# A change to a kernel

A Trainium2 kernel in raw Bass. Each change is traced through the code before it is run; then its result is given, and at the end why.

## The inputs

From the reference program:

~~~python
kernel_name = 'mk_seq_postln_d4_jaxref_r8_652be7'
~~~

The reference program's inputs, by name, type and shape:

~~~text
L0_attn_hidden_states: float32 [4, 1024, 128]
L0_attn_Wq: float32 [128, 128]
L0_attn_bq: float32 [128]
L0_attn_Wk: float32 [128, 128]
L0_attn_bk: float32 [128]
L0_attn_Wv: float32 [128, 128]
L0_attn_bv: float32 [128]
L0_attn_Wo: float32 [128, 128]
L0_attn_bo: float32 [128]
L0_attn_rel_bias: float32 [32, 16]
L0_ffn_weight: float32 [128, 128]
L0_ffn_alpha: float32 [1]
L0_ffn_bias: float32 [128]
L1_attn_W_qkv: float32 [384, 128]
L1_attn_conv_w: float32 [384, 1, 4]
L1_attn_W_z: float32 [128, 128]
L1_attn_W_b: float32 [16, 128]
L1_attn_W_a: float32 [16, 128]
L1_attn_dt_bias: float32 [16]
L1_attn_A_log: float32 [16]
L1_attn_W_out: float32 [128, 128]
L1_ffn_gate_w: float32 [128, 16]
L1_ffn_gate_b: float32 [16]
L1_ffn_shared_wg: float32 [128, 64]
L1_ffn_shared_wu: float32 [128, 64]
L1_ffn_shared_wd: float32 [64, 128]
L1_ffn_experts_wg: float32 [16, 128, 64]
L1_ffn_experts_wu: float32 [16, 128, 64]
L1_ffn_experts_wd: float32 [16, 64, 128]
L2_attn_W_attn: float32 [128, 256]
L2_attn_b_attn: float32 [256]
L2_attn_head_weights: float32 [16, 128]
L2_ffn_Wq: float32 [128, 128]
L2_ffn_bq: float32 [128]
L2_ffn_Wk: float32 [128, 128]
L2_ffn_bk: float32 [128]
L2_ffn_Wv: float32 [128, 128]
L2_ffn_bv: float32 [128]
L2_ffn_Wo: float32 [128, 128]
L2_ffn_bo: float32 [128]
L2_ffn_Wg: float32 [128, 8]
L2_ffn_bg: float32 [8]
L2_ffn_W1: float32 [8, 128, 512]
L2_ffn_b1: float32 [8, 512]
L2_ffn_W2: float32 [8, 512, 128]
L2_ffn_b2: float32 [8, 128]
L2_ffn_g1: float32 [128]
L2_ffn_be1: float32 [128]
L2_ffn_g2: float32 [128]
L2_ffn_be2: float32 [128]
L3_attn_adaptive_scale: float32 [16]
L3_attn_Wq: float32 [1024, 128]
L3_attn_bq: float32 [1024]
L3_attn_Wk: float32 [1024, 128]
L3_attn_bk: float32 [1024]
L3_attn_Wv: float32 [1024, 128]
L3_attn_bv: float32 [1024]
L3_attn_Wo: float32 [128, 1024]
L3_attn_bo: float32 [128]
L3_attn_gamma: float32 [128]
L3_attn_beta: float32 [128]
L3_ffn_Wr: float32 [128, 8]
L3_ffn_br: float32 [8]
L3_ffn_W1: float32 [8, 128, 512]
L3_ffn_b1: float32 [8, 512]
L3_ffn_W2: float32 [8, 512, 128]
L3_ffn_b2: float32 [8, 128]
~~~

## The kernel

This version passes the check below. Parts that the changes do not touch are left out, as marked.

~~~python
from contextlib import ExitStack
import numpy as np
import concourse.bass as bass
from concourse import mybir
P = 128
T = 1024
C = 128
H = 16
NT = T // P
BANK = 512
HALF = T // BANK
LN_EPS = 1e-5
# ... lines 13 to 16 left out
AX = mybir.AxisListType
SPLITS = 3
HD = C // H
STACK_QK = SPLITS * SPLITS * HD
STACK_FAR = SPLITS * NT
ROW_MAX = STACK_QK + STACK_FAR
STACK = ROW_MAX + 2
GROUP = 4
# ... lines 25 to 28 left out
    def at(self, n):
        return (self, self.start + n) if n > 0 else None
# ... lines 31 to 33 left out
    def wait(self, *marks):
        for mark in marks:
            if mark is not None and self.passed.get(mark[0], 0) < mark[1]:
                self.passed[mark[0]] = mark[1]
                self.items.append((mark[0].handle, mark[1]))
# ... lines 39 to 53 left out
class Ring:
    def __init__(self, buffers):
        self.buffers, self.done, self.at = buffers, [[] for _ in buffers], -1
    def take(self):
        self.at = (self.at + 1) % len(self.buffers)
        return self.at, self.buffers[self.at], self.done[self.at]
class Core:
    pass
class Stage:
    def __init__(self, core, name):
        self.core, self.name, self.nc, self.ctx = core, name, core.nc, ExitStack()
        self.pe, self.act, self.dve, self.pool, self.sp = (Lane() for _ in range(5))
        self.counts = []
    def sbuf(self, name, shape, dtype=F32):
        return self.ctx.enter_context(self.nc.sbuf_tensor(f"{self.name}_{name}", shape, dtype))
    def psum(self, name, n):
        return self.ctx.enter_context(self.nc.psum_tensor(f"{self.name}_{name}", [P, n, BANK], F32))
    def sem(self, name):
        count = self.core.counts.pop() if self.core.counts else self.core.new_count()
        count.start = count.value
        self.counts.append(count)
        return count
    def load(self, out, in_, count):
        return self.sp(self.nc.sync.dma_start, out, in_, sig=count, step=16)
# ... lines 78 to 97 left out
def banks4(bank):
    return bank.rearrange("p (n c) -> p n c", c=C)
def spread(ap, n):
    return ap[:, None, :].broadcast_to([ap.shape[0], n, ap.shape[1]])
# ... lines 102 to 104 left out
    def __init__(self, st, tag=""):
        self.st = st
# ... lines 107 to 115 left out
        self.last = None
    def __call__(self, src, dst, after):
        st, nc, n = self.st, self.st.nc, src.shape[1]
# ... lines 119 to 135 left out
        self.last = out
        return out
class Turn:
    def __init__(self, st, banks, tag=""):
        self.st, self.banks = st, banks
        self.turned = st.sem(f"turned{tag}")
        self.kept = st.sem(f"kept{tag}")
    def __call__(self, src, dst, after, copy_on="act"):
        st, nc = self.st, self.st.nc
        slot, bank, free = self.banks.take()
        for i in range(4):
            st.pe.wait(*after, *free, st.core.ident_ready)
            t = st.pe(nc.tensor.transpose, banks4(bank)[:, i, :], src[:, i, :], st.core.ident[:, :], sig=self.turned if i == 3 else None)
        if copy_on == "act":
            st.act.wait(t)
            kept = st.act(nc.scalar.copy, dst, bank, sig=self.kept)
        else:
            st.dve.wait(t)
            kept = st.dve(nc.vector.tensor_copy, dst, bank, sig=self.kept)
        self.banks.done[slot] = [kept]
        return kept
class Parts:
    def __init__(self, st, tag):
        self.st = st
        self.rest = st.sbuf(f"rest_{tag}", [P, T])
        self.parts = st.sbuf(f"parts_{tag}", [P, SPLITS, T], BF16)
        self.cast = st.sem(f"cast_{tag}")
        self.less = st.sem(f"less_{tag}")
        self.stored = st.sem(f"stored_{tag}")
        self.last = self.last_less = None
    def __call__(self, value, dram, after):
        st, nc = self.st, self.st.nc
        src, ready = value, after
# ... lines 169 to 180 left out
        self.last = st.load(dram.rearrange("s c t -> c s t"), self.parts[:, :, :], self.stored)
# ... lines 182 to 184 left out
    def __init__(self, st, per_unit, q_dram, k_dram, far_dram, near=None, strip=None, causal=False):
        self.st, self.q_dram, self.k_dram, self.far_dram = st, q_dram, k_dram, far_dram
        self.near, self.strip, self.causal = near, strip, causal
        self.scored, self.per_unit = st.sem("scored"), per_unit
# ... lines 189 to 191 left out
        self.loaded = [st.sem(f"stack_loaded{i}") for i in range(n)]
        self.max_row = [st.sem(f"max_row{i}") for i in range(n)]
        self.ready = [None] * n
        self.row_ready = [None] * n
        self.max_parts = st.sbuf("max_parts", [P, GROUP, NT, HALF])
        self.neg_max = st.sbuf("neg_max", [P, GROUP * NT])
# ... lines 198 to 200 left out
        self.max_scored = st.sem("max_scored")
        self.maxed = st.sem("maxed")
        self.joined = st.sem("max_joined")
        self.turned = st.sem("max_turned")
# ... lines 205 to 213 left out
        st, i = self.st, u % self.SLOTS
# ... lines 215 to 224 left out
        self.ready[i] = st.load(self.q_stack[i][STACK_QK:ROW_MAX, :, :], far, self.loaded[i])
    def maxima(self, u, ring):
        st, nc, i = self.st, self.st.nc, u % self.SLOTS
# ... lines 228 to 293 left out
    at = 0
# ... lines 295 to 302 left out
def project_small(st, ring, w, bias, scale, out, x_chn, done, w_ready, extra=()):
    nc = st.nc
    slot, banks, free = ring.take()
    for half in range(HALF):
        st.pe.wait(*free, *w_ready)
        mm = st.pe(nc.tensor.matmul, banks[:, half, :], w, x_chn[:, half * BANK:(half + 1) * BANK],
                   start=True, stop=True,
                   sig=st.projected if half == HALF - 1 else None)
# ... lines 311 to 313 left out
    ring.done[slot] = [kept]
    return kept
def values_small(st, ring, w, bias, out, x_chn, done, w_ready, extra=()):
    nc = st.nc
    slot, banks, free = ring.take()
    for n in range(NT):
        st.pe.wait(*free, *w_ready)
        mm = st.pe(nc.tensor.matmul, banks[:, n // 4, (n % 4) * C:(n % 4 + 1) * C],
                   x_chn[:, n * P:(n + 1) * P], w, start=True, stop=True,
                   sig=st.projected if n == NT - 1 else None)
# ... lines 324 to 326 left out
    ring.done[slot] = [kept]
    return kept
class Weighted:
    W = 32
    def __init__(self, st, heads, score_ring, out_ring, small_ring, exps, v_tok, ctx):
        self.st, self.heads, self.v_tok, self.ctx = st, heads, v_tok, ctx
        self.score_ring, self.out_ring, self.small_ring = score_ring, out_ring, small_ring
        self.exps, self.n_tile, self.n_half = exps, 0, 0
# ... lines 335 to 338 left out
        self.scored = heads.scored
        self.exped = st.sem("exped")
        self.weighted = st.sem("weighted")
        self.kept = st.sem("out_kept")
        self.turned = st.sem("out_turned")
        self.inverted = st.sem("sum_inverted")
# ... lines 345 to 352 left out
        self.zeroed = z
    def steps(self, u, v_at, c_at, g, v_ready):
        st, nc, heads = self.st, self.st.nc, self.heads
# ... lines 356 to 397 left out
        def weigh():
            m = self.n_half
            out = self.out_ring.buffers[m % len(self.out_ring.buffers)]
            st.pe.wait(self.kept.at(m + 1 - len(self.out_ring.buffers)), self.filled)
            for _ in range(2):
                kb, pair, n = pending.pop(0)
                st.pe.wait(self.exped.at(n + 1))
                for a in range(2):
                    j = 2 * pair + a
                    st.pe(nc.tensor.matmul, out[self.W * j:self.W * (j + 1), :],
                          v[:, kb, j, :], self.exps[n % len(self.exps)][:, a, :], start=kb == 0,
                          stop=kb == NT - 1, sig=self.weighted if a == 1 else None)
        def finish(half):
            m = self.n_half
            self.n_half += 1
            out, chn = self.out_ring.buffers[m % len(self.out_ring.buffers)], self.out_chn[m % 2]
            st.dve.wait(self.weighted.at(NT * 2 * (m + 1)), self.turned.at(m - 1))
            st.dve(nc.vector.tensor_copy, chn[:, :], out, sig=self.kept)
            tslot, bank, emptied = self.small_ring.take()
            st.pe.wait(*emptied)
            st.pe.wait(self.kept.at(m + 1))
            for n in range(4):
                st.pe(nc.tensor.transpose, banks4(bank)[:, n, :], chn[:, n * P:(n + 1) * P],
                      st.core.ident[:, :], sig=self.turned if n == 3 else None)
            rows = bank.rearrange("p (m w) -> p m w", w=self.W)
            st.dve.wait(self.turned.at(m + 1), self.context.at(4 * m))
            st.dve(nc.vector.reciprocal, self.r_sum[:, :], rows[:, :, HD], sig=self.inverted)
            at = c_at + half * (BANK // P)
            dst = self.ctx()[:, at:at + 4, g * GROUP * HD:(g + 1) * GROUP * HD]
            st.dve.wait(self.inverted.at(m + 1))
            for n in range(4):
                st.dve(nc.vector.tensor_tensor, dst[:, n, :].rearrange("p (j d) -> p j d", d=HD),
                       rows[:, n * GROUP:(n + 1) * GROUP, 0:HD],
                       along(self.r_sum[:, n * GROUP:(n + 1) * GROUP], HD), ALU.mult,
                       sig=self.context)
            self.small_ring.done[tslot] = [self.context.at(4 * (m + 1))]
        return [(scores, (half, kb, pair)) for half in range(HALF) for kb in range(NT)
                for pair in range(2)]
class Rows:
    def __init__(self, st, ring, tag=""):
        self.st, self.ring = st, ring
        self.multiplied = st.sem(f"rows_multiplied{tag}")
        self.added = st.sem(f"rows_added{tag}")
    def __call__(self, chn, w, bias, residual, out, after, n_k=1):
        st, nc = self.st, self.st.nc
        slot, bank, free = self.ring.take()
        tiles = banks4(bank)
        for n in range(4):
            for k in range(n_k):
                st.pe.wait(*free, *after)
                mm = st.pe(nc.tensor.matmul, tiles[:, n, :], chn(k, n), w(k), start=k == 0,
                           stop=k == n_k - 1,
                           sig=self.multiplied if n == 3 and k == n_k - 1 else None)
        st.dve.wait(mm, *after)
        added = st.dve(nc.vector.tensor_tensor, out, tiles, residual, ALU.add,
                       sig=self.added)
        self.ring.done[slot] = [added]
        if bias is not None:
            st.dve.wait(added)
            added = st.dve(nc.vector.tensor_tensor, out, out, spread(bias, 4), ALU.add, sig=self.added)
        return added
N_BUCKETS = 32
MAX_DISTANCE = 64
BIAS_SCALE = 8.0
ROW = 3 * P
def position_bias(core):
    st = Stage(core, "bias")
    nc, const = core.nc, core.const
# ... lines 466 to 471 left out
    part = st.sbuf("part", [STACK_FAR, 2, H], BF16)
# ... lines 473 to 477 left out
    loaded, done, chain = st.sem("loaded"), st.sem("multiplied"), st.sem("chain")
# ... lines 479 to 484 left out
    for e, row in enumerate((0, N_BUCKETS - 1)):
# ... lines 486 to 488 left out
        mm = st.pe(nc.tensor.matmul, ring[0:H, e, 0:ROW], table[:, :], hot[:, e, :], start=True,
                   stop=True, sig=done)
# ... lines 491 to 493 left out
    st.sp.wait(v)
# ... lines 495 to 502 left out
    st.sp.wait(v)
# ... lines 504 to 520 left out
    for n in range(2):
        hs = slice(n * H // 2, (n + 1) * H // 2)
        dst = far[:, hs, :].rearrange("p h (n t) -> p (h n) t", t=P)
# ... lines 524 to 530 left out
        st.sp.wait(f)
        t = st.load(core.far_bias[:, hs, :], far[:, hs, :], stored)
    core.bias_ready = t
    st.sp.wait(t)
    st.run()
def broadcast_rows(st, name, src, n, count, lane=None):
# ... lines 537 to 543 left out
def near_window(handle, row):
    ap = handle[row]
    return bass.AP(tensor=ap.tensor, offset=ap.offset, ap=[[1, P], [ROW, GROUP], [1, NEAR]])
def layer0(core):
# ... lines 548 to 557 stand in the diff
    for n in "qkvo":
        w[n] = st.sbuf(f"w{n}", [P, C])
        st.load(w[n][:, :], inp[f"L0_attn_W{n}"][:, :], w_loaded)
    bq, _ = column(st, "bq", inp["L0_attn_bq"], w_loaded)
    bk, _ = column(st, "bk", inp["L0_attn_bk"], w_loaded)
    bv, _ = broadcast_rows(st, "bv", inp["L0_attn_bv"], C, w_loaded)
    bo, w_ready = broadcast_rows(st, "bo", inp["L0_attn_bo"], C, w_loaded)
    x, xc = core.x_tok, core.x_chn
    x_loaded = [st.sem(f"x_loaded{b}") for b in range(nb)]
    turn = Turn(st, small_ring)
# ... lines 568 to 577 left out
    v_tok, ctx_tok = core.big[:, 0:nb * T], core.big[:, nb * T:2 * nb * T]
    v_tok = v_tok.rearrange("p (n c) -> p n c", c=C)
# ... lines 580 to 583 left out
    scale = 1.0 / np.sqrt(HD)
    stored, v_ready = [], []
    for b in range(nb):
        cols = xc[:, b * T:(b + 1) * T]
        wait = [w_ready, x_ready[b]]
        q = project_small(st, score_ring, w["q"][:, :], bq[:, 0:1], float(scale), value["q"][:, :],
                          cols, q_done, wait, [split_q.last_less])
# ... lines 591 to 595 left out
        v_ready.append(values_small(st, score_ring, w["v"][:, :], bv[:, :],
                                    v_tok[:, b * NT:(b + 1) * NT, :], cols, v_done, wait))
# ... lines 598 to 603 left out
    zero = st.pool(nc.gpsimd.memset, strip, 0.0, sig=strip_zero)
    units = [(g, b) for g in range(H // GROUP) for b in range(nb)]
    near_ready = {}
    def load_strip(g):
        raw = value["q"]
        st.sp.wait(stored[-1][0], split_q.last_less, strip_flipped.at(HALF * g))
# ... lines 610 to 612 left out
        for half in range(HALF):
            slot, bank, emptied = small_ring.take()
            st.pe.wait(*emptied, raw_ready)
# ... lines 616 to 618 left out
            st.act.wait(strip_flipped.at(flips), zero, heads.last_maxed if g else None)
# ... lines 620 to 634 left out
        at = BANK - n * P + half * BANK
        return strip[:, j, at:at + BANK], [strip_kept.at(HALF * (g + 1))]
    exps = [st.sbuf(f"exps{i}", [P, 2, BANK]) for i in range(4)]
    weighted = Weighted(st, heads, score_ring, out_ring, small_ring, [e[:, :, :] for e in exps],
                        lambda: v_tok, lambda: ctx_tok)
# ... lines 640 to 663 left out
    rows, norm = Rows(st, small_ring), Norm(st)
    done = weighted.context.at(4 * HALF * len(units))
# ... lines 666 to 672 left out
        tiles = slice(b * NT, (b + 1) * NT)
# ... lines 674 to 678 left out
    st = Stage(core, "tern")
    nc, inp = core.nc, core.inp
    x, xc, nb = core.x_tok, core.x_chn, core.n_batch
    banks = st.psum("p", 4)
    ring = Ring([banks[:, i, :] for i in range(4)])
    loaded, chain, summed = st.sem("loaded"), st.sem("chain"), st.sem("summed")
    w = st.sbuf("w", [P, C])
    up, down, total, delta = (st.sbuf(n, s) for n, s in (("up", [P, C]), ("down", [P, C]),
                                                         ("total", [P, 1]), ("delta", [P, 2])))
# ... lines 688 to 691 left out
    bias, t = broadcast_rows(st, "bias", inp["L0_ffn_bias"], C, loaded)
# ... lines 693 to 725 left out
def linear_attention(core):
# ... lines 727 to 812 left out
    for n in range(0, n_tiles, 8):
        slot, bank, free = pairs.take()
        for m in range(8):
            st.pe.wait(*free, decay, beta)
# ... lines 817 to 829 left out
    state = Ring([st.sbuf(f"state{i}", [P, T]) for i in range(2)])
# ... lines 831 to 836 left out
    def two(ap):
        return ap.rearrange("p (a b) -> p a b", a=HALF)
# ... lines 839 to 845 left out
    def head_norm(src, scale, eps_scale, out_scale, after, out):
# ... lines 847 to 851 left out
        root = st.act(nc.scalar.activation, two(norm_r[:, :]), bank, ACT.Sqrt, bias=small[:, 0:1],
                      scale=scale, sig=act_s)
        pairs.done[slot] = [root]
        st.dve.wait(root)
        inv = st.dve(nc.vector.reciprocal, norm_r[:, :], norm_r[:, :], sig=dve_s)
# ... lines 857 to 863 stand in the diff
    for b in range(nb):
        cols = xc[:, b * T:(b + 1) * T]
        conv_done = []
        for g in range(3):
            slot, bank, mm = product(w_qkv[:, g * C:(g + 1) * C], cols, ready)
# ... lines 869 to 891 left out
        row = gates_row[:, b * T:(b + 1) * T]
# ... lines 893 to 907 left out
        for vi in range(HD):
# ... lines 909 to 922 left out
            waiting.append((vi, ro, r, rs))
            if len(waiting) > 1:
                a = waiting.pop(0)
                read_out.done[a[3]] = [put(*a[:3])]
        a = waiting.pop(0)
# ... lines 928 to 936 left out
        for n in range(b * NT, (b + 1) * NT, 4):
            m0 = n - b * NT
            y = rows(lambda k, m: gated[:, (m0 + m) * P:(m0 + m + 1) * P], lambda k: w_out[:, :],
                     None, x[:, n:n + 4, :], x[:, n:n + 4, :], [gd])
        tiles = slice(b * NT, (b + 1) * NT)
        out = norm(x[:, tiles, :], x[:, tiles, :], [y])
# ... lines 943 to 949 stand in the diff
        slot, bank, free = self.pairs.take()
        return slot, bank[:, 0, :], free
class TopTwo:
    def __init__(self, st, tiles, n):
        self.st, self.tiles, self.n = st, tiles, n
# ... lines 955 to 1025 left out
def expert_ffn(core):
# ... lines 1027 to 1064 left out
    up_mm, silued, lifted, scaled, down_mm = (st.sem(n) for n in
# ... lines 1066 to 1068 left out
    for b in range(nb):
        for n in range(b * NT, (b + 1) * NT, 4):
# ... lines 1071 to 1073 left out
            def down(m, k, h, hslot, ready):
                rows = I1 if m == 0 else P
                for i in range(4):
                    st.pe.wait(*ofree, ready, w_ready)
# ... lines 1078 to 1120 left out
        tiles = slice(b * NT, (b + 1) * NT)
        done = norm(x[:, tiles, :], x[:, tiles, :], [y])
        for n in range(b * NT, (b + 1) * NT, 4):
            turn(x[:, n:n + 4, :], xc[:, n * P:n * P + BANK], [done])
    st.run()
def causal_attention(core):
# ... lines 1127 to 1136 stand in the diff
    bias = st.sbuf("bias", [P, 2])
    head_w = st.sbuf("head_w", [P, H, C])
    st.load(w[:, :], inp["L2_attn_W_attn"][:, :], loaded)
    st.load(bias[:, :], inp["L2_attn_b_attn_c"][:, :], loaded)
    w_ready = st.load(head_w[:, :, :], inp["L2_attn_head_weights"].rearrange("(o h) c -> o h c", o=1)
# ... lines 1142 to 1148 left out
    for b in range(nb):
        cols = xc[:, b * T:(b + 1) * T]
# ... lines 1151 to 1160 left out
    x_made, y_zero, exped, weighted = (st.sem(n) for n in (
        "x_made", "y_zero", "exped", "weighted"))
    inverted, scaled, summed = st.sem("inverted"), st.sem("scaled"), st.sem("summed")
    scored = heads.scored
    r_sum = st.sbuf("r_sum", [P, 2])
    part = [st.sbuf(f"part{i}", [P, 2, C]) for i in range(3)]
    units = [(b, g) for b in range(nb) for g in range(H // GROUP)]
# ... lines 1168 to 1173 left out
    def steps(u):
# ... lines 1175 to 1177 left out
        def start_batch():
            st.pool.wait(weighted.at(outs_of_batch * (b - 1)))
# ... lines 1180 to 1185 left out
        def scores(half, pair, kb):
# ... lines 1187 to 1190 left out
            banks = score_ring.buffers[t % 2]
            diagonal = kb >= half * QB
            lo = max(kb * P - half * BANK, 0)
            st.pe.wait(heads.row_ready[i], heads.ready[i])
            st.pe.wait(exped.at(t - 1), *(score_ring.done[t % 2] if t < 2 else ()))
# ... lines 1196 to 1204 left out
            st.act.wait(scored.at(t + 1), weighted.at(outs_of_pair * n["pair"]))
            st.act(nc.scalar.activation, e[:, :, kb, lo:BANK], banks[:, :, lo:BANK], ACT.Exp,
                   sig=exped)
            if kb == QB * (half + 1) - 1:
                st.pe.wait(exped.at(t + 1), x_made.at(2 * (b + 1)))
                for a in range(2):
                    for two in range(QB // 2):
                        weigh(half, 2 * pair + a, a, two)
                n["pair"] += 1
# ... lines 1214 to 1221 stand in the diff
                for kb in range(kbs):
                    st.pe(nc.tensor.matmul, out[:, m * (C + 1):(m + 1) * (C + 1)],
                          e[:, a, kb, nq * P:(nq + 1) * P], x_one[b % 2][:, kb, :],
                          start=kb == 0, stop=kb == kbs - 1,
                          sig=weighted if m == 1 and kb == kbs - 1 else None)
            both = out[:, 0:2 * (C + 1)].rearrange("p (m c) -> p m c", c=C + 1)
            st.dve.wait(weighted.at(o + 1), scaled.at(2 * o))
            st.dve(nc.vector.reciprocal, r_sum[:, :], both[:, :, C], sig=inverted)
            st.dve.wait(inverted.at(o + 1), w_ready, summed.at(o - 2))
# ... lines 1231 to 1235 left out
            st.pool.wait(scaled.at(2 * (o + 1)), y_zero.at(b + 1), summed.at(o))
            st.pool(nc.gpsimd.tensor_tensor, y[b % 2][:, at:at + 2, :], y[b % 2][:, at:at + 2, :],
                    p[:, :, :], ALU.add, sig=summed)
        def finish():
            tiles = slice(b * NT, (b + 1) * NT)
            st.dve.wait(summed.at(outs_of_batch * (b + 1)))
            st.dve(nc.vector.tensor_tensor, x[:, tiles, :], x[:, tiles, :], y[b % 2], ALU.add,
                   sig=x_added)
            out = norm(x[:, tiles, :], x[:, tiles, :], [x_added.at(b + 1)])
            for m in range(b * NT, (b + 1) * NT, 4):
                turn(x[:, m:m + 4, :], xc[:, m * P:m * P + BANK], [out])
# ... lines 1247 to 1252 left out
    def maxima(u):
# ... lines 1254 to 1259 left out
        def ahead(f, args):
# ... lines 1261 to 1267 left out
    interleave(range(len(units)), maxima, steps, lag=4)
    st.run()
E2, FF = 8, 512
def rotary_attention(core):
# ... lines 1272 to 1281 stand in the diff
    for n in "qkvo":
        w[n] = st.sbuf(f"w{n}", [P, C])
        st.load(w[n][:, :], inp[f"L2_ffn_W{n}"][:, :], w_loaded)
    bq, _ = column(st, "bq", inp["L2_ffn_bq"], w_loaded)
    bk, _ = column(st, "bk", inp["L2_ffn_bk"], w_loaded)
    bv, _ = broadcast_rows(st, "bv", inp["L2_ffn_bv"], C, w_loaded)
    bo, _ = broadcast_rows(st, "bo", inp["L2_ffn_bo"], C, w_loaded)
# ... lines 1289 to 1298 left out
    turned = Ring([core.big[:, i * T:(i + 1) * T] for i in range(2)])
    v_tok = core.big[:, 4 * T:4 * T + nb * T].rearrange("p (n c) -> p n c", c=C)
    rot_mm, rot_v = st.sem("rot_mm"), st.sem("rot_v")
    bias = {"q": bq, "k": bk}
    scale = {"q": HD ** -0.5, "k": 1.0}
    dram = {"q": core.q_parts, "k": core.k_parts}
    stored, v_ready = [], []
    def two(ap):
        return ap.rearrange("p (a b) -> p a b", a=HALF)
    for b in range(nb):
        cols = xc[:, b * T:(b + 1) * T]
        both = []
        for n in "qk":
# ... lines 1312 to 1315 left out
            for half in range(HALF):
                st.pe.wait(*free, ready)
# ... lines 1318 to 1342 left out
    affine = st.sem("affine")
    def finish(b):
        c = ctx[b % 2]
        done_b = weighted.context.at(4 * HALF * (H // GROUP) * (b + 1))
        for n in range(0, NT, 4):
            cslot, chn, free = ctx_chn.take()
            kept = turn_ctx(c[:, n:n + 4, :], chn[:, :], [done_b] + free)
            m0 = b * NT + n
            y = rows(lambda k, m: chn[:, m * P:(m + 1) * P], lambda k: w["o"][:, :], bo[:, :],
                     x[:, m0:m0 + 4, :], x1[:, m0:m0 + 4, :], [kept, w_ready])
            ctx_chn.done[cslot] = [y]
        tiles = slice(b * NT, (b + 1) * NT)
        out = norm(x1[:, tiles, :], x1[:, tiles, :], [y])
        st.dve.wait(out)
        v = st.dve(nc.vector.tensor_tensor, x1[:, tiles, :], x1[:, tiles, :], spread(g1[:, :], NT),
                   ALU.mult, sig=affine)
        st.dve.wait(v)
        v = st.dve(nc.vector.tensor_tensor, x1[:, tiles, :], x1[:, tiles, :], spread(be1[:, :], NT),
                   ALU.add, sig=affine)
        for n in range(b * NT, (b + 1) * NT, 4):
            turn(x1[:, n:n + 4, :], xc[:, n * P:n * P + BANK], [v])
# ... lines 1364 to 1459 left out
def block_experts(core):
# ... lines 1461 to 1501 left out
    norm, turn = Norm(st), Turn(st, ring)
    affine = st.sem("affine")
    for b in range(nb):
# ... lines 1505 to 1508 left out
        tiles = slice(b * NT, (b + 1) * NT)
# ... lines 1510 to 1523 left out
WIDE = 64
PAIRS = H // 2
def wide_attention(core):
    st = Stage(core, "wide")
# ... lines 1528 to 1537 stand in the diff
        st.load(wide_w[n], inp[f"L3_attn_W{n}_t"][:, :], loaded)
    w_o = wide_w["o"].rearrange("p (m c) -> p m c", c=C)
    st.load(w_o, inp["L3_attn_Wo_t"].rearrange("(m p) c -> p m c", p=P), loaded)
    bq, bk = st.sbuf("bq", [P, PAIRS]), st.sbuf("bk", [P, PAIRS])
    st.load(bq[:, :], inp["L3_attn_bq_c"][:, :], loaded)
# ... lines 1543 to 1757 stand in the diff
def entmax(st, logits, gates, n_tiles, after):
    nc, n = st.nc, E2
    s = st.sem("entmax")
    xs, diff, power, p = (st.sbuf(f"ent_{i}", [P, n_tiles, n]) for i in ("x", "diff", "power", "p"))
    low, width, mid, f_low, f, keep = (st.sbuf(f"ent_{i}", [P, n_tiles]) for i in (
        "low", "width", "mid", "f_low", "f", "keep"))
    high = st.sbuf("ent_high", [P, n_tiles])
    def dve(method, *args, **kw):
        nonlocal v
        st.dve.wait(v)
        v = st.dve(method, *args, sig=s, **kw)
# ... lines 1769 to 1893 left out
def build(nc, inp, const, out, n_batch, upto=99):
    core = Core()
    core.nc, core.inp, core.const, core.n_batch = nc, inp, const, n_batch
    with ExitStack() as ctx:
        def sbuf(name, shape, dtype=F32):
            return ctx.enter_context(nc.sbuf_tensor(name, shape, dtype))
# ... lines 1900 to 1903 left out
        core.new_count = lambda: Count(ctx.enter_context(nc.semaphore(f"count{next(names)}")))
# ... lines 1905 to 1989 left out
~~~

## The check

Each version is built for the chip and then run in the instruction-level simulator with its race detector on. The run must end, and the outputs must be finite and agree with the reference within bounds. A version can fail by a data race, a semaphore race, a deadlock, NaN or inf, wrong values, a read of memory that it has not written, or a refusal by the build. The simulator fills memory that was never written with NaN and refuses most reads of bytes that still belong to an earlier tile.

## Change 1, to the kernel above

~~~diff
--- before.py
+++ after.py
@@ -548,10 +548,10 @@
     st = Stage(core, "l0")
     nc, inp, const = core.nc, core.inp, core.const
     nb = core.n_batch
-    score_banks, small_banks, out_banks = st.psum("score", 4), st.psum("small", 2), st.psum("out", 2)
+    score_banks, small_banks, out_banks = st.psum("score", 4), st.psum("small", 3), st.psum("out", 1)
     score_ring = Ring([score_banks[:, 0:2, :], score_banks[:, 2:4, :]])
-    small_ring = Ring([small_banks[:, 0, :], small_banks[:, 1, :]])
-    out_ring = Ring([out_banks[:, 0, :], out_banks[:, 1, :]])
+    small_ring = Ring([small_banks[:, i, :] for i in range(3)])
+    out_ring = Ring([out_banks[:, 0, :]])
     st.projected = st.sem("projected")
     w_loaded = st.sem("w_loaded")
     w = {}
@@ -857,7 +857,7 @@
         st.dve.wait(inv)
         return st.dve(nc.vector.scalar_tensor_tensor, out, src, out_scale, norm_r[:, :], ALU.mult,
                       ALU.mult, sig=dve_s)
-    rows, norm = Rows(st, pairs_as_single(pairs)), Norm(st)
+    rows, norm = Rows(st, FirstBank(pairs)), Norm(st)
     turn = Turn(st, rows.ring)
     gated = st.sbuf("gated", [P, T])
     done = pad
@@ -943,7 +943,7 @@
         for n in range(b * NT, (b + 1) * NT, 4):
             turn(x[:, n:n + 4, :], xc[:, n * P:n * P + BANK], [out])
     st.run()
-class pairs_as_single:
+class FirstBank:
     def __init__(self, pairs):
         self.pairs, self.done = pairs, pairs.done
     def take(self):
@@ -1127,10 +1127,10 @@
     st = Stage(core, "caus")
     nc, inp, const, nb = core.nc, core.inp, core.const, core.n_batch
     x, xc = core.x_tok, core.x_chn
-    score_banks, small_banks, out_banks = st.psum("score", 4), st.psum("small", 2), st.psum("out", 2)
+    score_banks, small_banks, out_banks = st.psum("score", 4), st.psum("small", 3), st.psum("out", 1)
     score_ring = Ring([score_banks[:, 0:2, :], score_banks[:, 2:4, :]])
-    small_ring = Ring([small_banks[:, 0, :], small_banks[:, 1, :]])
-    out_ring = Ring([out_banks[:, 0, :], out_banks[:, 1, :]])
+    small_ring = Ring([small_banks[:, i, :] for i in range(3)])
+    out_ring = Ring([out_banks[:, 0, :]])
     st.projected = st.sem("projected")
     loaded = st.sem("loaded")
     w = st.sbuf("w", [P, 2 * C])
@@ -1214,8 +1214,8 @@
         def weigh(half, j, a, two):
             o = n["out"]
             n["out"] += 1
-            out, p = out_ring.buffers[o % 2], part[o % 3]
-            st.pe.wait(scaled.at(2 * (o - 1)))
+            out, p = out_ring.buffers[o % len(out_ring.buffers)], part[o % 3]
+            st.pe.wait(scaled.at(2 * (o + 1 - len(out_ring.buffers))))
             for m in range(2):
                 nq = 2 * two + m
                 kbs = half * QB + nq + 1
@@ -1272,10 +1272,10 @@
     st = Stage(core, "rot")
     nc, inp, const, nb = core.nc, core.inp, core.const, core.n_batch
     x, xc, x1 = core.x_tok, core.x_chn, core.x_mid
-    score_banks, small_banks, out_banks = st.psum("score", 4), st.psum("small", 2), st.psum("out", 2)
+    score_banks, small_banks, out_banks = st.psum("score", 4), st.psum("small", 3), st.psum("out", 1)
     score_ring = Ring([score_banks[:, 0:2, :], score_banks[:, 2:4, :]])
-    small_ring = Ring([small_banks[:, 0, :], small_banks[:, 1, :]])
-    out_ring = Ring([out_banks[:, 0, :], out_banks[:, 1, :]])
+    small_ring = Ring([small_banks[:, i, :] for i in range(3)])
+    out_ring = Ring([out_banks[:, 0, :]])
     st.projected = st.sem("projected")
     w_loaded = st.sem("w_loaded")
     w = {}
@@ -1528,10 +1528,9 @@
     nc, inp, const, nb = core.nc, core.inp, core.const, core.n_batch
     x, xc = core.x_tok, core.x_chn
     banks = st.psum("p", 8)
-    score_ring = Ring([banks[:, 0:2, :], banks[:, 2:4, :]])
-    turn_ring = Ring([banks[:, 4, :], banks[:, 5, :]])
-    out_ring = Ring([banks[:, 6, :]])
-    small_ring = Ring([banks[:, 7, :]])
+    score_banks = [banks[:, 0:2, :], banks[:, 2:4, :]]
+    out = banks[:, 4:6, :]
+    side = Ring([banks[:, 6:8, :]])
     loaded = st.sem("loaded")
     wide_w = {n: core.big[:, i * 8 * C:(i + 1) * 8 * C] for i, n in enumerate("qkvo")}
     for n in "qkv":
@@ -1543,215 +1542,228 @@
     st.load(bk[:, :], inp["L3_attn_bk_c"][:, :], loaded)
     scale = st.sbuf("scale", [P, PAIRS])
     two_heads = inp["L3_attn_adaptive_scale_c"]
+    own = [slice(a * WIDE, (a + 1) * WIDE) for a in range(2)]
+    other = own[::-1]
+    max_row = [WIDE, 0]
     for a in range(2):
-        st.load(scale[a * WIDE:(a + 1) * WIDE, :], two_heads[a:a + 1, :].broadcast_to([WIDE, PAIRS]), loaded)
-    head_rows = st.sbuf("head_rows", [2, P])
-    st.load(head_rows[:, :], const["head_rows"][:, :], loaded)
+        st.load(scale[own[a], :], two_heads[a:a + 1, :].broadcast_to([WIDE, PAIRS]), loaded)
     bv, _ = broadcast_rows(st, "bv", inp["L3_attn_bv"], H * WIDE, loaded)
     bo, _ = broadcast_rows(st, "bo", inp["L3_attn_bo"], C, loaded)
     gamma, _ = broadcast_rows(st, "gamma", inp["L3_attn_gamma"], C, loaded)
     beta, ready = broadcast_rows(st, "beta", inp["L3_attn_beta"], C, loaded)
     st.dve.wait(ready)
-    scaled = st.dve(nc.vector.tensor_scalar, scale[:, :], scale[:, :], WIDE ** -0.5, None, ALU.mult, sig=st.sem("scaled"))
+    scaled = st.dve(nc.vector.tensor_scalar, scale[:, :], scale[:, :], WIDE ** -0.5, None,
+                    ALU.mult, sig=st.sem("scaled"))
     q_pad = [[st.sbuf(f"q_pad{i}{a}", [P, T]) for a in range(2)] for i in range(2)]
-    k_chn = [st.sbuf(f"k_chn{i}", [P, T]) for i in range(2)]
+    k_pad = [[st.sbuf(f"k_pad{i}{a}", [P, T]) for a in range(2)] for i in range(2)]
+    q_bf = [st.sbuf(f"q_bf{a}", [P, T], BF16) for a in range(2)]
+    k_bf = st.sbuf("k_bf", [P, T], BF16)
     v_tok = [st.sbuf(f"v_tok{i}", [P, NT, C]) for i in range(2)]
     zeroed = st.sem("zeroed")
-    for i in range(2):
+    for a in range(2):
+        st.pool(nc.gpsimd.memset, q_bf[a][other[a], :], 0.0, sig=zeroed)
+        for i in range(2):
+            st.pool(nc.gpsimd.memset, q_pad[i][a][other[a], :], 0.0, sig=zeroed)
+            zero = st.pool(nc.gpsimd.memset, k_pad[i][a][other[a], :], 0.0, sig=zeroed)
+    st.pool.wait(zero)
+    for a in range(2):
+        for i in range(2):
+            row = slice(max_row[a], max_row[a] + 1)
+            zero = st.pool(nc.gpsimd.memset, k_pad[i][a][row, :], 1.0, sig=zeroed)
+    E_BUFS = 4
+    exps = [core.attn_w[:, i * T:(i + 1) * T] for i in range(E_BUFS)]
+    acc = [core.big[:, (4 + a) * T:(5 + a) * T] for a in range(2)]
+    inv = core.big[:, 6 * T:7 * T]
+    att = st.sbuf("att", [P, PAIRS, T])
+    neg_max = st.sbuf("neg_max", [P, 2 * NT])
+    max_rows = st.sbuf("max_rows", [2 * NT, P])
+    projected, q_kept, k_kept, v_kept, cast = (st.sem(n) for n in (
+        "projected", "q_kept", "k_kept", "v_kept", "cast"))
+    max_scored, maxed, max_turned, rows_kept, row_sent = (st.sem(n) for n in (
+        "max_scored", "maxed", "max_turned", "rows_kept", "row_sent"))
+    scored, exped, summed, weighted, out_kept = (st.sem(n) for n in (
+        "scored", "exped", "summed", "weighted", "out_kept"))
+    total, inverted, divided = (st.sem(n) for n in ("total", "inverted", "divided"))
+    units = [(b, m) for b in range(nb) for m in range(PAIRS)]
+    TILES = 2 * NT
+    ADDS = 2 * (NT - 1)
+    def two(ap):
+        return ap.rearrange("p (h t) -> p h t", h=HALF)
+    def project_q(u):
+        b, m = units[u]
+        slot, bank, emptied = side.take()
+        st.pe.wait(*emptied, ready)
+        for half in range(HALF):
+            st.pe(nc.tensor.matmul, bank[:, half, :], wide_w["q"][:, m * P:(m + 1) * P],
+                  xc[:, b * T + half * BANK:b * T + (half + 1) * BANK], start=True, stop=True,
+                  sig=projected)
+        st.dve.wait(projected.at(12 * u + 2), scaled, scored.at(TILES * (u - 1)))
         for a in range(2):
-            other = slice((1 - a) * WIDE, (2 - a) * WIDE)
-            zero = st.pool(nc.gpsimd.memset, q_pad[i][a][other, :], 0.0, sig=zeroed)
-    weights = Ring([st.sbuf(f"weights{i}", [P, T]) for i in range(3)])
-    turned_w = Ring([core.attn_w[:, :].rearrange("p (k q) -> p k q", k=NT),
-                      core.big[:, 4 * T:8 * T].rearrange("p (k q) -> p k q", k=NT),
-                      st.sbuf("turned_w2", [P, NT, BANK])[:, :, :]])
-    att = st.sbuf("att", [P, PAIRS, T])
-    neg_max = Ring([st.sbuf(f"neg_max{i}", [P, 1]) for i in range(4)])
-    sums = [st.sbuf(f"sums{i}", [P, NT // HALF, 2]) for i in range(2)]
-    inv = [st.sbuf(f"inv{i}", [P, NT // HALF, 2]) for i in range(2)]
-    inv_row = st.sbuf("inv_row", [2, BANK])
-    inv_all = st.sbuf("inv_all", [P, BANK])
-    projected, q_kept, k_kept, v_kept = (st.sem(n) for n in ("projected", "q_kept", "k_kept",
-                                                             "v_kept"))
-    scored, maxed, exped, turned, t_dve, t_act = (st.sem(n) for n in (
-        "scored", "maxed", "exped", "turned", "turned_dve", "turned_act"))
-    weighted, inverted, row_turned, row_kept, all_mm, all_kept, normed = (st.sem(n) for n in (
-        "weighted", "inverted", "row_turned", "row_kept", "all_mm", "all_kept", "normed"))
-    units = [(b, m) for b in range(nb) for m in range(PAIRS)]
-    used = [[None], [None]]
-    att_free = []
-    kept_of = {}
-    def project(u):
+            st.dve(nc.vector.tensor_scalar, two(q_pad[u % 2][a][own[a], :]), bank[own[a], :, :],
+                   bq[own[a], m:m + 1], scale[own[a], m:m + 1], ALU.add, ALU.mult, sig=q_kept)
+        side.done[slot] = [q_kept.at(2 * u + 2)]
+        st.act.wait(q_kept.at(2 * u + 2), max_scored.at(TILES * u))
+        for a in range(2):
+            st.act(nc.scalar.copy, q_bf[a][own[a], :], q_pad[u % 2][a][own[a], :], sig=cast)
+    def project_k(u):
         b, m = units[u]
-        i = u % 2
-        cols = xc[:, b * T:(b + 1) * T]
+        slot, bank, emptied = side.take()
+        st.pe.wait(*emptied)
+        for half in range(HALF):
+            st.pe(nc.tensor.matmul, bank[:, half, :], wide_w["k"][:, m * P:(m + 1) * P],
+                  xc[:, b * T + half * BANK:b * T + (half + 1) * BANK], start=True, stop=True,
+                  sig=projected)
+        st.act.wait(projected.at(12 * u + 4), ready, scored.at(TILES * (u - 1)))
+        for a in range(2):
+            st.act(nc.scalar.activation, two(k_pad[u % 2][a][own[a], :]), bank[own[a], :, :],
+                   ACT.Identity, bias=bk[own[a], m:m + 1], sig=k_kept)
+        st.act.wait(max_scored.at(TILES * u))
+        st.act(nc.scalar.activation, two(k_bf[:, :]), bank, ACT.Identity, bias=bk[:, m:m + 1],
+               sig=cast)
+        side.done[slot] = [cast.at(3 * u + 3)]
+    def project_v(u):
+        b, m = units[u]
         pair = slice(m * P, (m + 1) * P)
-        slot, bank, free = score_ring.take()
+        slot, bank, emptied = side.take()
+        st.pe.wait(*emptied)
+        for n in range(NT):
+            st.pe(nc.tensor.matmul, bank[:, n // 4, (n % 4) * P:(n % 4 + 1) * P],
+                  xc[:, b * T + n * P:b * T + (n + 1) * P], wide_w["v"][:, pair], start=True,
+                  stop=True, sig=projected)
+        st.dve.wait(projected.at(12 * u + 12), weighted.at(NT * (u - 1)))
+        st.dve(nc.vector.tensor_tensor, v_tok[u % 2][:, :, :],
+               bank.rearrange("p a (n c) -> p (a n) c", c=C), spread(bv[:, pair], NT), ALU.add,
+               sig=v_kept)
+        side.done[slot] = [v_kept.at(u + 1)]
+    def maximum(u, t):
+        a, n = t // NT, t % NT
+        slot, bank, emptied = side.take()
+        st.pe.wait(*emptied, cast.at(3 * u + 3), zero)
         for half in range(HALF):
-            st.pe.wait(*free, ready)
-            mm = st.pe(nc.tensor.matmul, bank[:, half, :], wide_w["q"][:, pair],
-                       cols[:, half * BANK:(half + 1) * BANK], start=True, stop=True, sig=projected)
+            st.pe(nc.tensor.matmul, bank[:, half, :], q_bf[a][:, n * P:(n + 1) * P],
+                  k_bf[:, half * BANK:(half + 1) * BANK], start=True, stop=True,
+                  sig=max_scored if half == HALF - 1 else None)
+        st.dve.wait(max_scored.at(TILES * u + t + 1), max_turned.at(u))
+        st.dve(nc.vector.tensor_reduce, neg_max[:, t:t + 1], bank, AX.XY, ALU.max, negate=True,
+               sig=maxed)
+        side.done[slot] = [maxed.at(TILES * u + t + 1)]
+    def send_maxima(u):
+        slot, bank, emptied = side.take()
+        st.pe.wait(*emptied)
+        st.pe(nc.tensor.transpose, bank[0:2 * NT, 0, 0:P], neg_max[:, :], core.ident[:, :],
+              sig=max_turned)
+        st.dve.wait(max_turned.at(u + 1), row_sent.at(32 * u))
+        st.dve(nc.vector.tensor_copy, max_rows[:, :], bank[0:2 * NT, 0, 0:P], sig=rows_kept)
+        side.done[slot] = [rows_kept.at(u + 1)]
+        st.sp.wait(rows_kept.at(u + 1), scored.at(TILES * (u - 1)), zero)
         for a in range(2):
-            own = slice(a * WIDE, (a + 1) * WIDE)
-            st.dve.wait(mm, scaled, *used[i])
-            q = st.dve(nc.vector.tensor_scalar,
-                       q_pad[i][a][own, :].rearrange("p (h t) -> p h t", h=HALF), bank[own, :, :],
-                       bq[own, m:m + 1], scale[own, m:m + 1], ALU.add, ALU.mult, sig=q_kept)
-        score_ring.done[slot] = [q]
-        slot, bank, free = score_ring.take()
+            row = slice(max_row[a], max_row[a] + 1)
+            st.load(q_pad[u % 2][a][row, :].rearrange("o (n t) -> (o n) t", t=P),
+                    max_rows[a * NT:(a + 1) * NT, :], row_sent)
+    def score(u, kb, a):
+        i, t = u % 2, TILES * u + 2 * kb + a
+        bank, e = score_banks[t % 2], exps[t % E_BUFS]
+        st.pe.wait(q_kept.at(2 * u + 2), k_kept.at(2 * u + 2), row_sent.at(32 * (u + 1)), zero)
+        st.pe.wait(exped.at(t - 1))
         for half in range(HALF):
-            st.pe.wait(*free)
-            mm = st.pe(nc.tensor.matmul, bank[:, half, :], wide_w["k"][:, pair],
-                       cols[:, half * BANK:(half + 1) * BANK], start=True, stop=True,
-                       sig=projected)
-        st.act.wait(mm, ready, *used[i])
-        k = st.act(nc.scalar.activation, k_chn[i][:, :].rearrange("p (h t) -> p h t", h=HALF), bank,
-                   ACT.Identity, bias=bk[:, m:m + 1], sig=k_kept)
-        score_ring.done[slot] = [k]
-        slot, bank, free = score_ring.take()
-        for n in range(NT):
-            st.pe.wait(*free)
-            mm = st.pe(nc.tensor.matmul, bank[:, n // 4, (n % 4) * P:(n % 4 + 1) * P],
-                       cols[:, n * P:(n + 1) * P], wide_w["v"][:, pair], start=True, stop=True, sig=projected)
-        st.dve.wait(mm, *used[i])
-        v = st.dve(nc.vector.tensor_tensor, v_tok[i][:, :, :],
-                   bank.rearrange("p a (n c) -> p (a n) c", c=C), spread(bv[:, pair], NT), ALU.add, sig=v_kept)
-        score_ring.done[slot] = [v]
-        kept_of[u] = (q, k, v)
-    count = {"copy": 0}
-    def score(u, half, a, n):
-        i = u % 2
-        q, k, v = kept_of[u]
-        qn = half * (NT // HALF) + n
-        slot, bank, free = score_ring.take()
-        for part in range(HALF):
-            st.pe.wait(*free, q, k, zero)
-            mm = st.pe(nc.tensor.matmul, bank[:, part, :], q_pad[i][a][:, qn * P:(qn + 1) * P],
-                       k_chn[i][:, part * BANK:(part + 1) * BANK], start=True, stop=True, sig=scored)
-        ms, m1, mfree = neg_max.take()
-        st.dve.wait(mm, *mfree)
-        mx = st.dve(nc.vector.tensor_reduce, m1[:, :], bank, AX.XY, ALU.max, negate=True, sig=maxed)
-        ws, w, wfree = weights.take()
-        st.act.wait(mx, *wfree, *sums_free[half % 2])
-        e = st.act(nc.scalar.activation, w[:, :].rearrange("p (h t) -> p h t", h=HALF), bank,
-                   ACT.Exp, bias=m1[:, 0:1], accum_out=sums[half % 2][:, n, a:a + 1], sig=exped)
-        score_ring.done[slot] = [e]
-        neg_max.done[ms] = [e]
-        return ws, w, e
-    sums_free = [[], []]
-    def turn_weights(state, a, n, w, ws, e):
-        tw, wait = state[a]
-        for part in range(2):
-            slot, bank, free = turn_ring.take()
-            for k in range(4):
-                kb = part * 4 + k
-                st.pe.wait(*free, e)
-                mm = st.pe(nc.tensor.transpose, banks4(bank)[:, k, :], w[:, kb * P:(kb + 1) * P],
-                           core.ident[:, :], sig=turned)
-            dst = tw[:, part * 4:part * 4 + 4, n * P:(n + 1) * P]
-            count["copy"] += 1
-            if count["copy"] % 2:
-                st.dve.wait(mm, *wait)
-                c = st.dve(nc.vector.tensor_copy, dst, banks4(bank), sig=t_dve)
-                state["dve"] = c
-            else:
-                st.act.wait(mm, *wait)
-                c = st.act(nc.scalar.copy, dst, banks4(bank), sig=t_act)
-                state["act"] = c
-            turn_ring.done[slot] = [c]
-        weights.done[ws] = [mm]
-    def weigh(u, half, state):
+            st.pe(nc.tensor.matmul, bank[:, half, :], k_pad[i][a][:, kb * P:(kb + 1) * P],
+                  q_pad[i][a][:, half * BANK:(half + 1) * BANK], start=True, stop=True,
+                  sig=scored if half == HALF - 1 else None)
+        before = t - E_BUFS
+        bu, bkb = before // TILES, before % TILES // 2
+        st.act.wait(scored.at(t + 1), weighted.at(NT * bu + bkb + 1),
+                    summed.at(ADDS * bu + 2 * max(bkb - 1, 0) + before % 2 + 1))
+        st.act(nc.scalar.activation, two(e), bank, ACT.Exp, sig=exped)
+        if kb == 0:
+            return
+        st.dve.wait(exped.at(t + 1))
+        if kb == 1:
+            st.dve.wait(total.at(u))
+            st.dve(nc.vector.tensor_tensor, acc[a], exps[(t - 2) % E_BUFS], e, ALU.add, sig=summed)
+        else:
+            st.dve.wait(summed.at(ADDS * u + 2 * (kb - 2) + a + 1))
+            st.dve(nc.vector.tensor_tensor, acc[a], acc[a], e, ALU.add, sig=summed)
+    def weigh(u, kb):
+        t = TILES * u + 2 * kb
+        st.pe.wait(exped.at(t + 2), v_kept.at(u + 1), out_kept.at(u))
+        for half in range(HALF):
+            for a in range(2):
+                last = half == HALF - 1 and a == 1
+                st.pe(nc.tensor.matmul, out[own[a], half, :], v_tok[u % 2][:, kb, own[a]],
+                      exps[(t + a) % E_BUFS][:, half * BANK:(half + 1) * BANK], start=kb == 0,
+                      stop=kb == NT - 1, sig=weighted if last else None)
+    def divide(u):
         b, m = units[u]
-        i = u % 2
-        s = half % 2
-        oslot, out, ofree = out_ring.take()
-        for kb in range(NT):
+        st.act.wait(weighted.at(NT * (u + 1)), att_used[b])
+        st.act(nc.scalar.copy, two(att[:, m, :]), out, sig=out_kept)
+        slot, bank, emptied = side.take()
+        st.pe.wait(*emptied, summed.at(ADDS * (u + 1)), core.const_ready)
+        for half in range(HALF):
             for a in range(2):
-                own = slice(a * WIDE, (a + 1) * WIDE)
-                st.pe.wait(*ofree, state['dve'], state['act'], kept_of[u][2])
-                mm = st.pe(nc.tensor.matmul, out[own, :], v_tok[i][:, kb, own],
-                           state[a][0][:, kb, :], start=kb == 0, stop=kb == NT - 1, sig=weighted)
-        for a in range(2):
-            turned_w.done[state["slots"][a]] = [mm]
-        used[i] = [mm]
-        st.dve.wait(state['e'], *inv_free[s])
-        r = st.dve(nc.vector.reciprocal, inv[s][:, :, :], sums[s][:, :, :], sig=inverted)
-        sums_free[s] = [r]
-        slot, bank, free = small_ring.take()
-        for n in range(NT // HALF):
-            st.pe.wait(*free, r)
-            t = st.pe(nc.tensor.transpose, bank[0:2, n * P:(n + 1) * P], inv[s][:, n, :],
-                      core.ident[:, :], sig=row_turned)
-        inv_free[s] = [t]
-        st.act.wait(t, *row_free)
-        row = st.act(nc.scalar.copy, inv_row[:, :], bank[0:2, :], sig=row_kept)
-        st.pe.wait(row, ready)
-        mm2 = st.pe(nc.tensor.matmul, bank, head_rows[:, :], inv_row[:, :], start=True, stop=True, sig=all_mm)
-        row_free[:] = [mm2]
-        st.act.wait(mm2, *all_free)
-        full = st.act(nc.scalar.copy, inv_all[:, :], bank, sig=all_kept)
-        small_ring.done[slot] = [full]
-        st.dve.wait(full, mm, *att_free)
-        done = st.dve(nc.vector.tensor_tensor, att[:, m, half * BANK:(half + 1) * BANK], out,
-                      inv_all[:, :], ALU.mult, sig=normed)
-        all_free[:] = [done]
-        out_ring.done[oslot] = [done]
-        return done
-    inv_free, row_free, all_free = [[], []], [], []
-    rows, norm, turn = Rows(st, small_ring), Norm(st), Turn(st, turn_ring, "_x")
-    affine, resid = st.sem("affine"), st.sem("resid")
+                last = half == HALF - 1 and a == 1
+                st.pe(nc.tensor.matmul, bank[own[a], half, :], core.ones[:, 0:WIDE],
+                      acc[a][:, half * BANK:(half + 1) * BANK], start=True, stop=True,
+                      sig=total if last else None)
+        st.dve.wait(total.at(u + 1), divided.at(u))
+        st.dve(nc.vector.reciprocal, two(inv), bank, sig=inverted)
+        side.done[slot] = [inverted.at(u + 1)]
+        st.dve.wait(inverted.at(u + 1), out_kept.at(u + 1))
+        st.dve(nc.vector.tensor_tensor, att[:, m, :], att[:, m, :], inv, ALU.mult, sig=divided)
+    one_bank = FirstBank(side)
+    rows, norm, turn = Rows(st, one_bank), Norm(st), Turn(st, one_bank)
     mid = st.sbuf("mid", [P, NT, C])
-    def finish(b, done):
+    affine = st.sem("affine")
+    att_used = [None]
+    def finish(b):
         tiles = slice(b * NT, (b + 1) * NT)
+        st.dve.wait(affine.at(3 * b))
         for n in range(0, NT, 4):
             y = rows(lambda k, m: att[:, k, (n + m) * P:(n + m + 1) * P], lambda k: w_o[:, k, :],
-                     bo[:, :], x[:, b * NT + n:b * NT + n + 4, :], mid[:, n:n + 4, :], [done],
-                     n_k=PAIRS)
-        att_free[:] = [y]
-        v = norm(mid[:, :, :], mid[:, :, :], [y])
-        st.dve.wait(v)
-        v = st.dve(nc.vector.tensor_tensor, mid[:, :, :], mid[:, :, :], spread(gamma[:, :], NT),
-                   ALU.mult, sig=affine)
-        st.dve.wait(v)
-        v = st.dve(nc.vector.tensor_tensor, mid[:, :, :], mid[:, :, :], spread(beta[:, :], NT),
-                   ALU.add, sig=affine)
-        st.dve.wait(v)
-        v = st.dve(nc.vector.tensor_tensor, x[:, tiles, :], x[:, tiles, :], mid[:, :, :], ALU.add, sig=affine)
-        v = norm(x[:, tiles, :], x[:, tiles, :], [v])
+                     bo[:, :], x[:, b * NT + n:b * NT + n + 4, :], mid[:, n:n + 4, :],
+                     [divided.at(PAIRS * (b + 1))], n_k=PAIRS)
+        att_used.append(y)
+        norm(mid[:, :, :], mid[:, :, :], [y])
+        st.dve.wait(norm.last)
+        st.dve(nc.vector.tensor_tensor, mid[:, :, :], mid[:, :, :], spread(gamma[:, :], NT),
+               ALU.mult, sig=affine)
+        st.dve.wait(affine.at(3 * b + 1))
+        st.dve(nc.vector.tensor_tensor, mid[:, :, :], mid[:, :, :], spread(beta[:, :], NT),
+               ALU.add, sig=affine)
+        st.dve.wait(affine.at(3 * b + 2))
+        st.dve(nc.vector.tensor_tensor, x[:, tiles, :], x[:, tiles, :], mid[:, :, :], ALU.add,
+               sig=affine)
+        v = norm(x[:, tiles, :], x[:, tiles, :], [affine.at(3 * b + 3)])
         for n in range(b * NT, (b + 1) * NT, 4):
             turn(x[:, n:n + 4, :], xc[:, n * P:n * P + BANK], [v])
-    late, blocks = [], []
-    def flush(keep):
-        while len(late) > keep:
-            state, a, n, w, ws, e, last, u, half = late.pop(0)
-            turn_weights(state, a, n, w, ws, e)
-            if last:
-                state["e"] = e
-                blocks.append((u, half, state))
-    def flush_blocks():
-        while blocks:
-            u, half, state = blocks.pop(0)
-            done = weigh(u, half, state)
-            if half == HALF - 1 and units[u][1] == PAIRS - 1:
-                finish(units[u][0], done)
+    def end_unit(u):
+        weigh(u, NT - 1)
+        divide(u)
+        if units[u][1] == PAIRS - 1:
+            finish(units[u][0])
+    project_q(0), project_k(0), project_v(0)
+    for t in range(TILES):
+        maximum(0, t)
+    send_maxima(0)
+    FIRST_MAX = 3
     for u in range(len(units)):
-        if u == 0:
-            project(0)
-        for half in range(HALF):
-            state = {"slots": []}
-            for a in range(2):
-                slot, tw, wait = turned_w.take()
-                state["slots"].append(slot)
-                state[a] = (tw, wait)
-                for n in range(NT // HALF):
-                    ws, w, e = score(u, half, a, n)
-                    late.append((state, a, n, w, ws, e, a == 1 and n == NT // HALF - 1, u, half))
-                    flush(1)
-                    flush_blocks()
-            if half == 0 and u + 1 < len(units):
-                project(u + 1)
-    flush(0)
-    flush_blocks()
+        ahead = u + 1 < len(units)
+        todo = list(range(TILES)) if ahead else []
+        for step in range(TILES):
+            kb, a = step // 2, step % 2
+            if ahead and step in (0, 1, 2):
+                (project_q, project_k, project_v)[step](u + 1)
+            if todo and step >= FIRST_MAX:
+                maximum(u + 1, todo.pop(0))
+            score(u, kb, a)
+            if todo and step >= FIRST_MAX and len(todo) > TILES - 2 - step:
+                maximum(u + 1, todo.pop(0))
+            if ahead and not todo and step == TILES - 2:
+                send_maxima(u + 1)
+            if a == 1 and kb:
+                weigh(u, kb - 1)
+            elif a == 1 and u:
+                end_unit(u - 1)
+    end_unit(len(units) - 1)
     st.run()
 ENTMAX_ITER = 25
 GATE_FLOOR = 1e-9
~~~

### Trace

1. The hunks in order.
- l0, caus and rot: PSUM goes from 4+2+2 banks to 4+3+1. `small_ring` has three slots and `out_ring` one.
- linear and the class: `pairs_as_single` becomes `FirstBank`.
- caus `weigh`: buffer and wait now follow `len(out_ring.buffers)`.
- wide: score banks 0-3, `out` banks 4-5, one `side` slot in banks 6-7. Scores are computed with keys on partitions. New are `k_pad`, `q_bf`, `k_bf`, `max_rows`, `acc`, `inv`, a max row sent by DMA, new semaphores and a new schedule. `head_rows`, `weights` and `turned_w` go.

2. Does one out bank break `Weighted`? The wait is `self.kept.at(m + 1 - len(self.out_ring.buffers))`. At m=0 it is None, at m=1 it is kept 1, at m=5 it is kept 5. `finish` of half m-1 emits that copy before `weigh` runs for half m. The copy itself waits `turned.at(m - 1)`, emitted earlier. No loop arises, and the bank is empty when rewritten.

3. caus: at o=0 there is no wait, at o=1 `scaled.at(2)`, at o=7 `scaled.at(14)`. Each output gives two scaled increments, after the reciprocal on the same DVE queue, so every read of the bank is covered. DVE also waits `summed.at(o - 2)`, which Pool emitted before. Eight banks in all. Other uses of the small banks stand in lines left out.

4. `FirstBank` is a module-level name, resolved when the stage runs. It shares `done` with its ring, so `done[slot]` set by `Rows` or `Turn` is seen by the next `side.take()`.

5. Wide space: removed are 8192 (k_chn), 12288 (weights), 16384 (turned_w2), and about 4.6 KiB of rows. Added are 16384 (k_pad), 4096 (q_bf), 2048 (k_bf), 512 and small. The sum falls. `wide_w` fills big 0..4T; `acc` and `inv` fill 4T..7T, inside the 4T:8T used before. `attn_w` viewed as k=8 with up to 512 queries was 4096 columns, so four slots of 1024 fit.

6. Is the max row placed right? For a=0, `own` is 0..63 and the row is 64; for a=1, 64..127 and row 0. `k_pad` is zeroed there, then `st.pool.wait(zero)`, then 1.0. Thus k_pad.T @ q_pad gives score plus the negated maximum per query. `zero` is rebound to the last memset before any closure runs, and PE and SP both wait on it. Start partitions are 0 or 64. The shift comes from bf16 scores, but it is the same for every key of a query, so it cancels in the quotient.

7. Projection counts: 2+2+8 projected per unit, read as 12u+2, 12u+4, 12u+12. `q_kept` and `k_kept` give 2, `cast` 3. `q_pad[u % 2]` is rewritten after `scored.at(16(u-1))`, the end of unit u-2. `q_bf` and `k_bf` wait `max_scored.at(16u)`, all maxima of unit u-1. `v_tok` waits `weighted.at(8(u-1))`; project_v(u) is issued at step 2 of unit u-1, after end_unit(u-2) at step 1. In `project_k` the bank is released by `cast`, which follows the `k_kept` activations; the Trainium skill calls the ScalarE queue strict FIFO.

8. Maxima schedule, 16 items: step 3 leaves 14, step 4 leaves 12, step 5 leaves 10, step 6 leaves 8, step 7 leaves 7, then one each to 0 at step 14, where `send_maxima` fires. No unit misses its row. The transpose waits `emptied`, which is `maxed.at(16u+16)`, because the last taker of the single slot was the last maximum. All 16 columns are written. Rewriting `neg_max` waits `max_turned.at(u)`.

9. Row DMAs: two of 16 per unit, waited as 32(u+1). Could unit u+1 increments fill a unit u wait? They are issued after `rows_kept.at(u+2)`, whose copy waits `row_sent.at(32(u+1))`. Closed. The row in `q_pad[u % 2]` is overwritten after `scored.at(16(u-1))`; ACT and DVE touch only `own` rows. The destination is one partition viewed as `(o n) t`, 8 runs of 128, against 8 source partitions. The elements match in order: query n*128+t. The leading step is inside a partition, which the Trainium skill's page "DMA: Bandwidth & Descriptors" makes doubtful, since it says the DGE takes the partition from dim 0. How the builder lowers a count-1 partition merged this way is not in the printed lines. This stays the open risk.

10. Score ring: t=0, 1 no wait; t=2 waits exped 1; t=17 waits exped 16. The bank t%2 was last used by t-2. `exps` reuse: t=3 gives before=-1, weighted.at(0) and summed.at(0), both None. At t=4, weighted 1 and summed 1: add number 1 reads tile 0. At t=6, bkb=1: weighted 2, summed 1, where tile 2 is also read. At t=18, before=14: weighted 8, summed 13. end_unit(0) emitted weighted 8 at step 1 of unit 1, one step before. Every wait names an increment emitted earlier, so no cycle forms.

11. `acc`: kb=1 waits `total.at(u)`, emitted by divide(u-1) at step 1; kb=2, a=0 waits summed 14u+1; kb=7, a=1 waits 14u+12 and makes 14u+14. The divide waits `summed.at(14(u+1))`. Correct counts.

12. `weigh`: kb=0 waits `out_kept.at(u)`. The two heads write partitions 0-63 and 64-127, disjoint quadrants, so each `start` clears only its own bits. `total` uses the same layout. `core.ones` and `core.const_ready` are not printed; both are used as existing members. `inv` waits `divided.at(u)`, and ACT's copy precedes the DVE multiply by `out_kept.at(u+1)`.

13. `finish`: at b=0 `att_used[0]` is None; for b=1 it is y of batch 0, emitted in end_unit(7), before divide(8). `affine` counts 3b+1..3b+3 match. xc of batch b is rewritten after transposes that follow all its projections on PE.

14. Weighing: the counts, slots and banks all close. The riskiest new access is the one-partition row DMA, ordered by `row_sent.at(32 * (u + 1))` before the score matmuls. Its AP form and the unprinted `core.ones` are the residue. The forecast is a pass; were it to fail, a refused or wrongly addressed row copy would be the likely place.

Verdict before the run: it passes the check (chance of passing: 78 in 100).

### Result

The version was refused by the build.

~~~text
AssertionError: Cannot rearrange SBTensorHandle or PSumTensorHandle across different partitions
  line 1999, in kernel: build(nc, inp, const, out, n_batch)
  line 1959, in build: stage(core)
  line 1746, in wide_attention: send_maxima(0)
  line 1661, in send_maxima: st.load(q_pad[u % 2][a][row, :].rearrange("o (n t) -> (o n) t", t=P),
~~~

## Trying a fix

Step 9 left this open as a risk. Line 1661, reached through `send_maxima(0)` at line 1746, asks for `(o n) t`, which merges the partition dimension of `q_pad` with a free one. The build refuses that regrouping. A repair must keep source and destination in plain slices: one query block per DMA, with the `row_sent` totals raised to match.

~~~diff
--- before.py
+++ after.py
@@ -1653,5 +1653,5 @@
         st.pe(nc.tensor.transpose, bank[0:2 * NT, 0, 0:P], neg_max[:, :], core.ident[:, :],
               sig=max_turned)
-        st.dve.wait(max_turned.at(u + 1), row_sent.at(32 * u))
+        st.dve.wait(max_turned.at(u + 1), row_sent.at(16 * TILES * u))
         st.dve(nc.vector.tensor_copy, max_rows[:, :], bank[0:2 * NT, 0, 0:P], sig=rows_kept)
         side.done[slot] = [rows_kept.at(u + 1)]
@@ -1659,10 +1659,12 @@
         for a in range(2):
             row = slice(max_row[a], max_row[a] + 1)
-            st.load(q_pad[u % 2][a][row, :].rearrange("o (n t) -> (o n) t", t=P),
-                    max_rows[a * NT:(a + 1) * NT, :], row_sent)
+            for n in range(NT):
+                st.load(q_pad[u % 2][a][row, n * P:(n + 1) * P],
+                        max_rows[a * NT + n:a * NT + n + 1, :], row_sent)
     def score(u, kb, a):
         i, t = u % 2, TILES * u + 2 * kb + a
         bank, e = score_banks[t % 2], exps[t % E_BUFS]
-        st.pe.wait(q_kept.at(2 * u + 2), k_kept.at(2 * u + 2), row_sent.at(32 * (u + 1)), zero)
+        st.pe.wait(q_kept.at(2 * u + 2), k_kept.at(2 * u + 2), row_sent.at(16 * TILES * (u + 1)),
+                   zero)
         st.pe.wait(exped.at(t - 1))
         for half in range(HALF):
~~~

Each DMA now has shape [1, 128] on both sides, and no partition is regrouped. Sixteen DMAs of 16 give 256 increments per unit, which both waits count in full; the next unit's DMAs still follow the DVE copy that waited for them. New are more DMAs and a larger semaphore value. What remains is a fault that the refusal hid, such as the unprinted `core.ones`, the SBUF total or a race later in the stage. A pass is likelier than not. Chance of passing: 77 in 100.

The patched version passed the check.

The run confirms that plain slices satisfy the build and that both 256-per-unit waits hold under the checker; the patched version was not run on a chip. The patch cures the fault for the check. It gives up the two-DMA form: a unit now sends 16 row DMAs. "A repair must keep source and destination in plain slices" is too strong: the message refuses only a rearrangement across partitions. No other printed view needs mending.

## Why change 1 failed

The rule is the build's, as the message puts it for an `SBTensorHandle` or `PSumTensorHandle`: in raw Bass a `rearrange` of an SBUF or PSUM tensor may not group dim 0 with a free dimension, and a size of 1 for that dimension does not exempt it. The Trainium skill's page "SBUF — State Buffer" agrees in that a compute engine's operand takes its partitions from dim 0 alone; the assertion itself is the builder's. Before the change, the inverse sums reached `inv_row` through a transpose and a copy, with no such view.

On a chip. The build refuses this version, so no program exists and nothing reaches a chip.

The trace in hindsight. Step 9 reached the right line, then compared element order and left the form as an "open risk", on the ground that the lowering was not printed. Step 14 still forecast a pass, with a refused row copy as the likely place of a failure.

The first question was one of legality, before lowering or order: `o` is dim 0 of an SBUF tensor and ends inside a group. The printed code gives a warning by contrast. Its on-chip views keep the partition letter alone, as in `"p (n c) -> p n c"`, `"p h (n t) -> p (h n) t"` and `"p a (n c) -> p (a n) c"`. Groups that involve dim 0, such as `"(m p) c -> p m c"`, stand on an input in DRAM. The new view is the only printed on-chip one that merges dim 0.

The schedule in step 8 and the `exps` waits in step 10 hold on a recount, and the patched version passed with both unchanged. The total in step 9, 32(u+1), fitted two DMAs per unit and had to rise with their number.

To carry over. When a change to a raw Bass kernel adds a `rearrange` on an SBUF or PSUM tensor, check that dim 0 stands alone in the output pattern: there the builder refuses to group it with a free dim even when the slice holds a single partition.
